# A change to a kernel

A Trainium2 kernel in raw Bass. Each change is traced through the code before it is run; then its result is given, and at the end why.

## The inputs

From the reference program:

~~~python
kernel_name = 'mk_gnn_preln_d4_gnn_r16_9e0f8b'
~~~

The reference program's inputs, by name, type and shape:

~~~text
x: float32 [6250, 96]
src: int32 [100000]
dst: int32 [100000]
L0_gnn_qW: float32 [96, 96]
L0_gnn_kW: float32 [96, 96]
L0_gnn_vW: float32 [96, 96]
L1_gnn_W: float32 [96, 96]
L1_gnn_b: float32 [96]
L3_gnn_W1: float32 [96, 96]
L3_gnn_b1: float32 [96]
L3_gnn_W2: float32 [96, 96]
L3_gnn_b2: float32 [96]
~~~

## The kernel

This version passes the check below. Parts that the changes do not touch are left out, as marked.

~~~python
from contextlib import ExitStack, contextmanager
import concourse.bass as bass
from concourse import mybir
ALU = mybir.AluOpType
ACT = mybir.ActivationFunctionType
AX = mybir.AxisListType
F32, F16, BF16, F8 = mybir.dt.float32, mybir.dt.float16, mybir.dt.bfloat16, mybir.dt.float8e4
I32, U8 = mybir.dt.int32, mybir.dt.uint8
P = 128
NODES, EDGES, D, HEADS = 6250, 100000, 96, 4
DH = D // HEADS
TILES = -(-NODES // P)
LAST = NODES - (TILES - 1) * P
GROUP = 2 * P
GROUPS = -(-NODES // GROUP)
WIDE = GROUPS * GROUP
PAIRS = (TILES + 1) // 2
BTILES = 2 * PAIRS
RUN = 36
CAP = P * RUN
SCAN = 125
COLS = EDGES // SCAN
CHUNK = 5
CHUNKS = GROUPS // CHUNK
AV = D + HEADS + 1
RING = 7
BODIES = TILES // RING
PANEL = TILES * P
# ... lines 29 to 34 left out
class Sig:
    def __init__(self, ctx, nc, name):
        self.sem = ctx.enter_context(nc.semaphore(name))
        self.count = 0
        self.frames = []
    def now(self, more=0):
        value = self.count + more
        for i, per in self.frames:
            if per:
                value = i * per + value
        return self, value
    def by(self, ins, n=1):
        ins.then_inc(self.sem, n)
        self.count += n
        return self.now()
def wait(eng, *tokens):
    for sig, value in tokens:
        if not isinstance(value, int) or value > 0:
            eng.wait_ge(sig.sem, value)
def settle(eng, spare):
    eng.sem_inc(spare.sem, 1)
class Net:
    def __init__(self, nc, ctx):
        self.nc = nc
        self.v, self.a, self.pe, self.pool, self.sp = nc.vector, nc.scalar, nc.tensor, nc.gpsimd, nc.sync
        self.sigs = []
        def sig(name):
            self.sigs.append((name, Sig(ctx, nc, name)))
# ... lines 63 to 68 stand in the diff
        self.used = sig("used")
        self.free = sig("free")
        self.done = sig("done")
        self.ring = [sig(f"ring{r}") for r in range(RING)]
        for s, start in ((self.se, 1), (self.used, RING - 1), (self.free, RING),
                         (self.done, RING)):
            self.pe.sem_inc(s.sem, start)
            s.count = start
    def buf(self, ctx, name, shape, dt):
        return ctx.enter_context(self.nc.sbuf_tensor(name, shape, dt))
    def bank(self, ctx, name, dt=F32):
        return ctx.enter_context(self.nc.psum_tensor(name, [P, 2048 // mybir.dt.size(dt)], dt))
    def V(self, ins):
        return self.sv.by(ins)
    def A(self, ins):
        return self.sa.by(ins)
    def E(self, ins):
        return self.se.by(ins)
    def G(self, ins):
        return self.sg.by(ins)
    def meet(self, *engines):
        own = [(self.v, self.sv), (self.a, self.sa), (self.pe, self.se), (self.pool, self.sg)]
        for e in engines:
            for _, s in own:
                wait(e, s.now())
    @contextmanager
    def loop(self, trips, **per):
        start = {n: s.count for n, s in self.sigs}
        if self.se.frames:
            for e in (self.v, self.a, self.pe, self.pool, self.sp):
                settle(e, self.spare)
        with self.nc.Fori(0, trips) as i:
            for n, s in self.sigs:
                s.frames.append((i, per.get(n, 0)))
            yield i
        found = {n: s.count - start[n] for n, s in self.sigs if s.count != start[n]}
        if found != per:
            raise ValueError(f"increments in one pass: {found}")
        for n, s in self.sigs:
            s.frames.pop()
            s.count = start[n] + trips * per.get(n, 0)
def over(ap, n):
    return ap.unsqueeze(2).to_broadcast([ap.shape[0], ap.shape[1], n])
def under(ap, n):
    return ap.unsqueeze(1).to_broadcast([ap.shape[0], n, ap.shape[1]])
def layernorm_relu(n, s):
    v, a = n.v, n.a
    m, var, rstd = s.col
    n.meet(v, a)
    t = n.V(v.tensor_reduce(m[:], s.X[:], AX.X, ALU.add))
    wait(v, t)
    t = n.V(v.tensor_scalar(m[:], m[:], 1.0 / D, None, ALU.mult))
    wait(v, t)
    t = n.V(v.tensor_tensor(s.H[:], s.X[:], over(m[:], D), ALU.subtract))
    wait(a, t)
    t = n.A(a.square(s.T, s.H[:]))
    wait(v, t)
    t = n.V(v.tensor_reduce(var[:], s.T, AX.X, ALU.add))
    wait(v, t)
    t = n.V(v.tensor_scalar(var[:], var[:], 1.0 / D, EPS_LN, ALU.mult, ALU.add))
    t = inv_sqrt(n, rstd, var, t)
    wait(v, t)
    return n.V(v.scalar_tensor_tensor(s.H[:], s.H[:], 0.0, over(rstd[:], D), ALU.max, ALU.mult))
def inv_sqrt(n, y, x, t):
    wait(n.a, t)
    t = n.A(n.a.sqrt(y[:], x[:]))
# ... lines 135 to 157 stand in the diff
                    wait(pe, moved[j // 4])
                if j >= 4:
                    wait(pe, ends[j - 4])
# ... lines 161 to 264 stand in the diff
        n.V(v.scalar_tensor_tensor(s.idx[:], s.slots[:, 1, :, :], 1.0,
                                   under(base[:], BTILES), ALU.max, ALU.add))
        t = n.V(v.tensor_scalar(s.slotmax[:], s.slots[:, 0, :, :].rearrange("p k g -> p (k g)"), 0.5, None,
                                ALU.is_gt, ALU.add, accum_out=s.full[:]))
        wait(pe, t)
        t = n.E(pe.matmul(pc[0:1, 0:1], s.ones[:, 0:1], s.full[:], start=True, stop=True))
        wait(v, t)
        n.V(v.tensor_copy(s.filled[:], pc[0:1, 0:1]))
        n.meet(v, a, pe, pool)
def attention_and_adjacency(n, s, ctx):
    nc, v, a, pe, pool, sp = n.nc, n.v, n.a, n.pe, n.pool, n.sp
    CP = 2 * CHUNKS
    UP = GROUPS // 2 + 1
    HOT32 = 5
    class Stage:
        def __init__(self, name, per):
            self.sem, self.per = ctx.enter_context(nc.semaphore(name)), per
            pe.sem_inc(self.sem, per)
        def at(self, pair, e):
            return self, pair * self.per + (e + 1 + self.per)
        def by(self, ins):
            ins.then_inc(self.sem, 1)
    hot, turned, copied, wide = (Stage(f"at_{x}", CP) for x in ("hot", "turned", "copied", "wide"))
    queried, scored, clipped, exped = (Stage(f"at_{x}", CP) for x in ("queried", "scored", "clipped", "exped"))
    weighted, summed = Stage("at_weighted", CP), Stage("at_summed", CP)
    q_in, normed, stored = Stage("at_q_in", 2), Stage("at_normed", 2), Stage("at_stored", 2)
    built_c, built_t, out_c, out_t = (Stage(f"at_{x}", 2 * UP) for x in ("built_c", "built_t", "out_c", "out_t"))
    ix = [n.buf(ctx, f"ix{i}", [P, GROUPS], I32) for i in range(2)]
    sd = [n.buf(ctx, f"sd{i}", [P, 2, GROUPS], F32) for i in range(2)]
    q3 = [n.buf(ctx, f"q3_{i}", [P, 3, D], BF16) for i in range(2)]
    kv = [n.buf(ctx, f"kv_{i}", [P, GROUPS, 2 * D], F32) for i in range(2)]
    row = [n.buf(ctx, f"row_{i}", [P, WIDE], F8) for i in range(2)]
    col = [n.buf(ctx, f"col_{i}", [P, 2 * GROUPS, P], F8) for i in range(2)]
    hs = [n.buf(ctx, f"hs{i}", [P, CHUNK, P], BF16) for i in range(2)]
    hd = [n.buf(ctx, f"hd{i}", [P, CHUNK, GROUP], BF16) for i in range(2)]
# ... lines 300 to 306 left out
    pt = n.bank(ctx, "pt", BF16)
    pq = [n.bank(ctx, f"pq{i}") for i in range(2)]
    pr = n.bank(ctx, "pr")
    pa = [n.bank(ctx, f"pa{i}") for i in range(4)]
    def gather(X, b):
        wait(pool, weighted.at(X, CHUNKS * (b + 1) - 1 - CP))
        t = n.G(pool.tensor_copy(ix[b][:], s.idx[:, 2 * X + b, :]))
        wait(pool, t)
        settle(pool, n.spare)
        for g in range(GROUPS):
            pool.indirect_dma_start(kv[b][:, g, :], None, s.kv_d, bass.IndirectOffsetOnAxis(
                ap=ix[b][:, g:g + 1], axis=0)).then_inc(n.kv[b].sem, 16)
    def store(X, b):
        for t in (out_c.at(X, UP * (b + 1) - 1), out_t.at(X, UP * (b + 1) - 1)):
            wait(sp, t)
            settle(sp, n.spare)
        sp.dma_start(s.c_d[2 * X + b, :, :], row[b][:].bitcast(U8)).then_inc(n.row.sem, 16)
        sp.dma_start(s.t_d[2 * X + b, :, :], col[b][:].bitcast(U8).rearrange("p m e -> p (m e)")).then_inc(n.row.sem, 16)
        wait(sp, (n.row, X * 64 + 32 * (b + 1)))
        sp.sem_inc(stored.sem, 1)
    def units(e):
        g1 = (e % CHUNKS + 1) * CHUNK
        return [(g // 2 + UP * (e // CHUNKS), g - g % 2, g % 2 + 1)
                for g in range(g1 - CHUNK, g1) if g % 2 == 1 or g == GROUPS - 1]
    def one_hots(X, e):
        b, k, g0 = e // CHUNKS, e % 2, (e % CHUNKS) * CHUNK
        if g0 == 0:
            wait(v, hot.at(X, e - 1))
            t = n.V(v.tensor_copy(sd[b][:], s.slots[:, :, 2 * X + b, :]))
            wait(v, t)
        wait(v, queried.at(X, e - 2), wide.at(X, e - 2))
        for g in range(CHUNK):
            v.tensor_scalar(hs[k][:, g, :], s.count1[:, 0:P], sd[b][:, 0, g0 + g:g0 + g + 1], None, ALU.is_equal)
            t = v.tensor_scalar(hd[k][:, g, :], s.count1[:], sd[b][:, 1, g0 + g:g0 + g + 1], None, ALU.is_equal)
        hot.by(t)
    def turn(X, e):
        wait(pe, hot.at(X, e), copied.at(X, e - 1))
# ... lines 344 to 346 left out
    def copy_turned(X, e):
        wait(a, turned.at(X, e), queried.at(X, e - 2))
        copied.by(a.activation(hsT[e % 2][:].rearrange("p g e -> p (g e)"), pt[:, 0:CHUNK * P], ACT.Copy))
    def copy_wide(X, e):
        wait(a, hot.at(X, e), summed.at(X, e - HOT32))
        wide.by(a.activation(hs32[e % HOT32][:], hs[e % 2][:], ACT.Copy))
    def copy_q(X, b):
        wait(a, queried.at(X, CHUNKS * (b + 1) - 1 - CP))
        q_in.by(a.activation(q3[b][:], s.q3[:, 2 * X + b, :, :], ACT.Copy))
    def query(X, e):
        b, k = e // CHUNKS, e % 2
        wait(pe, copied.at(X, e), scored.at(X, e - 2))
        if e % CHUNKS == 0:
            wait(pe, q_in.at(X, b))
        for g in range(CHUNK):
            for part in range(3):
                t = pe.matmul(pq[k][:, g * D:(g + 1) * D], hsT[k][:, g, :], q3[b][:, part, :],
                              start=part == 0, stop=part == 2)
        queried.by(t)
    def build(X, e):
        k, b, g0 = e % 2, e // CHUNKS, (e % CHUNKS) * CHUNK
        for g in range(CHUNK):
            at = g0 + g
            u, half = at // 2 + UP * b, at % 2
            last = half == 1 or at == GROUPS - 1
            bc, bt = pa[2 * (u % 2)], pa[2 * (u % 2) + 1]
            if half == 0:
                wait(pe, out_c.at(X, u - 2), out_t.at(X, u - 2))
            t = pe.matmul(bc[:, half * GROUP:(half + 1) * GROUP], hs[k][:, g, :], hd[k][:, g, :], start=True, stop=True)
            if last:
                built_c.by(t)
            for m in range(2):
                t = pe.matmul(bt[:, half * GROUP + m * P:half * GROUP + (m + 1) * P],
# ... lines 380 to 382 left out
    def evacuate_c(X, e):
        b = e // CHUNKS
        if e % CHUNKS == 0:
            wait(v, stored.at(X, b - 2))
        for u, g, count in units(e):
            wait(v, built_c.at(X, u), out_c.at(X, u - 1))
# ... lines 389 to 392 left out
    def evacuate_t(X, e):
        b = e // CHUNKS
        if e % CHUNKS == 0:
            wait(a, stored.at(X, b - 2))
        for u, g, count in units(e):
            wait(a, built_t.at(X, u))
# ... lines 399 to 401 left out
    def score(X, e):
        b, k, g0 = e // CHUNKS, e % 2, (e % CHUNKS) * CHUNK
        if g0 == 0:
            wait(v, (n.kv[b], X * (16 * GROUPS) + 16 * GROUPS))
        wait(v, queried.at(X, e), clipped.at(X, e - 2), exped.at(X, e - 2))
# ... lines 407 to 409 left out
        wait(v, scored.at(X, e))
# ... lines 411 to 413 left out
    def exponent(X, e):
        k = e % 2
        wait(a, clipped.at(X, e), summed.at(X, e - 2))
        exped.by(a.activation(wv[k][:, :, D:D + HEADS], sc[k][:].rearrange("p (g h) -> p g h", h=HEADS), ACT.Exp))
    def weigh(X, e):
        b, k, g0 = e // CHUNKS, e % 2, (e % CHUNKS) * CHUNK
        wait(v, exped.at(X, e))
# ... lines 421 to 424 left out
    def total(X, e):
        b, k, g0 = e // CHUNKS, e % 2, (e % CHUNKS) * CHUNK
        wait(pe, weighted.at(X, e), wide.at(X, e))
        if g0 == 0:
            wait(pe, normed.at(X, b - 1))
# ... lines 430 to 433 left out
    def normalize(X, e):
        b = e // CHUNKS
        wait(v, summed.at(X, e), normed.at(X, b - 2))
# ... lines 437 to 442 left out
        wait(v, n.sv.now())
        normed.by(v.tensor_copy(s.odeg[:, bass.ds(2 * X + b, 1)], pr[:, AV - 1:AV]))
    def step(X, c, first=False):
# ... lines 446 to 476 left out
        step(0, c, first=True)
# ... lines 478 to 487 left out
    for sig in n.kv:
        sig.count += 16 * GROUPS * PAIRS
    n.meet(v, a, pe, pool, sp)
    for e in (v, a, pe, pool, sp):
        wait(e, (n.row, 64 * PAIRS), normed.at(PAIRS - 1, 1), out_t.at(PAIRS - 1, 2 * UP - 1))
    t = n.V(v.tensor_reduce(s.most[:], most[:], AX.X, ALU.max))
    n.meet(v, a, pe, pool, sp)
def aggregate(n, s, ps, panels, U, cols, finish):
    pe, sp = n.pe, n.sp
    mat = s.t_d if panels else s.c_d
    if not panels:
        wait(sp, n.done.now())
    def body(i):
        used0, free0, done0 = n.used.now(), n.free.now(), n.done.now()
        for r in range(RING):
            if panels or r == RING - 1:
                wait(sp, (n.done, done0[1] + (r + 1) - RING))
            else:
                wait(sp, (n.used, used0[1] + (r + 1) - (RING - 1)))
            settle(sp, n.spare)
            slot = s.ring[:, r, :]
            if panels:
                src = mat[RING * i + r, :, 0:PANEL]
                n.ring[r].by(sp.dma_start(slot, src), 16)
            else:
                src = mat[r * RING:(r + 1) * RING, :, bass.ds(i * (RING * P), RING * P)].rearrange("t p e -> p t e")
                n.ring[r].by(sp.dma_start(slot.rearrange("p (t e) -> p t e", t=RING), src), 16)
        w8 = s.ring[:].bitcast(F8)
        if panels:
            for r in range(RING):
                wait(pe, n.ring[r].now(), (n.free, free0[1] + (r + 1) - RING))
                settle(pe, n.spare)
                w = w8[:, r, :].rearrange("p (k e) -> p k e", e=P)
                for k in range(TILES):
                    t = pe.matmul(ps[r][:, 0:cols], w[:, k, :], U[:, k, 0:cols], start=k == 0, stop=k == TILES - 1)
                t = n.done.by(t)
                finish(i, r, ps[r], t)
        else:
            ends = []
            for r in range(RING):
                wait(pe, n.ring[r].now())
                settle(pe, n.spare)
                w = w8[:, r, :].rearrange("p (t j e) -> p t j e", t=RING, j=RING)
                for q in range(RING):
                    for j in range(RING):
                        if r == 0 and q == 0:
                            wait(pe, (n.free, free0[1] + (j + 1) - RING))
                            settle(pe, n.spare)
                        t = pe.matmul(ps[j][:, 0:cols], w[:, q, j, :], U[:, r * RING + q, 0:cols],
                                      start=r == q == 0, stop=r == q == RING - 1)
                        if r == q == RING - 1:
                            ends.append(n.done.by(t))
                if r < RING - 1:
                    n.used.by(t)
            for j in range(RING):
                finish(i, j, ps[j], ends[j])
# ... lines 544 to 553 left out
def softmax_dense(n, s, ps):
    v, a = n.v, n.a
    t_h = layernorm_relu(n, s)
    with ExitStack() as ctx:
        cols = 4 * D + 1
        U = n.buf(ctx, "u1", [P, TILES, cols], F16)
# ... lines 560 to 570 left out
        def finish(i, j, p_, t):
# ... lines 572 to 590 left out
        body = aggregate(n, s, ps, False, U, cols, finish)
        with n.loop(BODIES, used=RING - 1, free=RING, done=RING, sv=7 * RING, sa=RING,
                    **{f"ring{r}": 16 for r in range(RING)}) as i:
# ... lines 594 to 619 left out
def appnp_dense(n, s, ps):
# ... lines 621 to 623 left out
    with ExitStack() as ctx:
# ... lines 625 to 632 left out
        def finish_into(Un):
            def finish(i, j, p_, t):
# ... lines 635 to 640 left out
                t = n.V(v.scalar_tensor_tensor(uf[j][:], z[j][:], g[:, tile], s.H[:, tile, :].rearrange("p a d -> p (a d)"),
                                               ALU.mult, ALU.add))
                wait(a, t)
                n.A(a.activation(UF[:, tile, :], uf[j][:].unsqueeze(1), ACT.Copy))
                hi = Un[:, tile, 0:D].rearrange("p a d -> p (a d)")
                t = n.A(a.activation(hi, uf[j][:], ACT.Copy))
                wait(v, t)
                t = n.V(v.tensor_tensor(res[j][:], uf[j][:], hi, ALU.subtract))
                wait(a, t)
                n.A(a.activation(Un[:, tile, D:2 * D].rearrange("p a d -> p (a d)"), res[j][:], ACT.Copy, scale=LO))
            return finish
        per = dict(free=RING, done=RING, sv=2 * RING, sa=4 * RING,
                   **{f"ring{r}": 16 for r in range(RING)})
        with n.loop(STEPS // 2, **{k: 2 * BODIES * c for k, c in per.items()}):
            for U, Un in ((Ua, Ub), (Ub, Ua)):
                n.meet(pe)
                body = aggregate(n, s, ps, True, U, 2 * D, finish_into(Un))
                with n.loop(BODIES, **per) as i:
                    n.meet(v, a)
                    body(i)
        n.meet(v, a, pe, n.pool)
        appnp_end(n, s, UF[:])
def gcn_begin(n, s):
    v = n.v
    t_h = layernorm_relu(n, s)
    deg, dinv, g = s.col
    wait(v, t_h)
    t = n.V(v.tensor_scalar(deg[:], s.ideg[:], 1.0, None, ALU.add))
    t = inv_sqrt(n, dinv, deg, t)
    wait(v, t)
    n.V(v.tensor_scalar(g[:], dinv[:], 1.0 / SCALE, None, ALU.mult))
def gcn_dense(n, s, ps):
# ... lines 673 to 676 left out
    with ExitStack() as ctx:
        U = n.buf(ctx, "u3", [P, TILES, 3 * D], F16)
# ... lines 679 to 681 left out
        t = n.V(v.scalar_tensor_tensor(UD[:], s.H[:], SCALE, over(dinv[:], D), ALU.mult, ALU.mult))
# ... lines 683 to 685 left out
        def close(i, j, t, scale):
            tile = bass.ds(RING * i + j, 1)
            wait(v, t)
            t = n.V(v.tensor_tensor(z[j][:], z[j][:], UD[:, tile, :].rearrange("p a d -> p (a d)"), ALU.add))
            wait(v, t)
            n.V(v.tensor_scalar(s.T[:, tile, :].rearrange("p a d -> p (a d)"), z[j][:], scale[:, tile], None, ALU.mult))
        def finish1(i, j, p_, t):
            wait(a, t)
            t = n.A(a.activation(lo[j][:], p_[:, D:2 * D], ACT.Copy, scale=1.0 / LO))
            wait(v, t)
            t = n.free.by(v.tensor_tensor(z[j][:], lo[j][:], p_[:, 0:D], ALU.add))
            close(i, j, t, g)
        n.meet(v, a, pe)
        body = aggregate(n, s, ps, False, U, 2 * D, finish1)
        with n.loop(BODIES, sv=2 * RING, sa=RING, **ring_per) as i:
            n.meet(v, a)
            body(i)
        n.meet(v, a, pe, n.pool)
def gcn_second_dense(n, s, ps):
# ... lines 705 to 707 left out
    with ExitStack() as ctx:
        U = n.buf(ctx, "u4", [P, TILES, 3 * D], BF16)
# ... lines 710 to 712 left out
        t = n.V(v.tensor_tensor(UD[:], s.H[:], over(dinv[:], D), ALU.mult))
        wait(v, t)
        t = n.V(v.tensor_copy(s.T, UD[:]))
        for part in range(3):
            o = U[:, :, part * D:(part + 1) * D]
            wait(a, t)
            t = n.A(a.activation(o, s.T, ACT.Copy))
            if part < 2:
                wait(v, t)
                t = n.V(v.tensor_tensor(s.T, s.T, o, ALU.subtract))
        def finish(i, j, p_, t):
            tile = bass.ds(RING * i + j, 1)
            wait(a, t)
            t = n.A(a.activation(lo[j][:], p_[:, 2 * D:3 * D], ACT.Copy))
            wait(v, t)
            t = n.V(v.tensor_tensor(z[j][:], lo[j][:], p_[:, D:2 * D], ALU.add))
            wait(v, t)
            t = n.free.by(v.tensor_tensor(z[j][:], z[j][:], p_[:, 0:D], ALU.add))
            wait(v, t)
            t = n.V(v.tensor_tensor(z[j][:], z[j][:], UD[:, tile, :].rearrange("p a d -> p (a d)"), ALU.add))
            wait(v, t)
            n.V(v.tensor_scalar(s.T[:, tile, :].rearrange("p a d -> p (a d)"), z[j][:], dinv[:, tile], None, ALU.mult))
        n.meet(v, a, pe)
        body = aggregate(n, s, ps, False, U, 3 * D, finish)
        with n.loop(BODIES, sv=3 * RING, sa=RING, **ring_per) as i:
            n.meet(v, a)
            body(i)
        n.meet(v, a, pe, n.pool)
class Store:
    pass
def add_to_x(n, s):
    def finish(i, j, p_, t):
        x = s.X[:, bass.ds(RING * i + j, 1), :].rearrange("p a d -> p (a d)")
        wait(n.v, t)
        return n.V(n.v.tensor_tensor(x, p_, x, ALU.add))
    return finish
def relu_to_h(n, s):
    def finish(i, j, p_, t):
        wait(n.a, t)
        return n.A(n.a.activation(s.H[:, bass.ds(RING * i + j, 1), :].rearrange("p a d -> p (a d)"), p_, ACT.Relu))
    return finish
def relu_add_to_x(n, s):
    def finish(i, j, p_, t):
        x = s.X[:, bass.ds(RING * i + j, 1), :].rearrange("p a d -> p (a d)")
# ... lines 757 to 779 stand in the diff
        v, a, pe, pool, sp = n.v, n.a, n.pe, n.pool, n.sp
        s = Store()
        s.kv_d = nc.dram_tensor("kv_rows", [NODES, 2 * D], F32).ap()
        s.c_d = nc.dram_tensor("adjacency", [BTILES, P, WIDE], U8).ap()
        s.t_d = nc.dram_tensor("adjacency_t", [BTILES, P, WIDE], U8).ap()
        s.X = n.buf(top, "X", [P, TILES, D], F32)
        s.H = n.buf(top, "H", [P, TILES, D], F32)
        s.R = n.buf(top, "T", [P, BTILES, D], F32)
        s.T = s.R[:, 0:TILES, :]
        s.ident = n.buf(top, "ident", [P, P], F32)
        s.identb = n.buf(top, "identb", [P, P], BF16)
        s.count1 = n.buf(top, "count1", [P, GROUP], BF16)
        s.tri = n.buf(top, "tri", [P, P], BF16)
        s.ones = n.buf(top, "ones", [P, P], F32)
        s.odeg = n.buf(top, "odeg", [P, BTILES], F32)
        s.ideg = n.buf(top, "ideg", [P, TILES], F32)
        s.most = n.buf(top, "most_all", [P, 1], F32)
        s.full = n.buf(top, "full", [P, 1], F32)
        fits = n.buf(top, "fits", [1, 1], I32)
        s.filled = n.buf(top, "filled", [1, 1], F32)
        s.col = [n.buf(top, f"col{i}", [P, TILES], F32) for i in range(3)]
        s.stage = n.buf(top, "stage", [P, RING, D], F32)
        s.aT = n.buf(top, "aT", [P, RING * P], F32)
        wq = n.buf(top, "wq", [D, 3 * D], F32)
        wl = [n.buf(top, f"wl{i}", [D + 1, D], F32) for i in range(3)]
        t = n.V(v.memset(s.X[:, TILES - 1, :], 0.0))
        for i, w in enumerate((qw, kw, vw)):
            sp.dma_start(wq[:, i * D:(i + 1) * D], w).then_inc(n.ld.sem, 16)
        for b_, w, bias in zip(wl, (w1, w31, w32), (b1, b31, b32)):
            sp.dma_start(b_[0:D, :], w).then_inc(n.ld.sem, 16)
            sp.dma_start(b_[D:D + 1, :], bias.rearrange("(a n) -> a n", a=1)).then_inc(n.ld.sem, 16)
        sp.dma_start(s.X[:, 0:TILES - 1, :],
                     x_in[0:NODES - LAST, :].rearrange("(k p) f -> p k f", p=P)).then_inc(n.ld.sem, 16)
        wait(sp, t)
        sp.dma_start(s.X[0:LAST, TILES - 1, :], x_in[NODES - LAST:NODES, :]).then_inc(n.ld.sem, 16)
        n.ld.count += 16 * 11
        t_loaded = n.ld.now()
        n.G(pool.memset(s.ones[:], 1.0))
        n.G(pool.memset(s.ident[:], 0.0))
        t = n.G(pool.iota(s.count1[:], [[1, GROUP]], base=1, channel_multiplier=0,
                          allow_small_or_imprecise_dtypes=True))
        wait(pool, t)
        n.G(pool.affine_select(out=s.ident[:], in_=s.ident[:], compare_op=ALU.not_equal, fill=1.0, base=0,
# ... lines 823 to 854 stand in the diff
            high = n.buf(ctx, "high", [1, 1], F32)
            wait(pe, n.sv.now())
            t = n.E(pe.matmul(pf[0:1, 0:P], s.most[:], s.ident[:], start=True, stop=True))
            wait(v, t)
            t = n.V(v.tensor_reduce(high[:], pf[0:1, 0:P], AX.X, ALU.max))
            wait(v, t)
            t = n.V(v.tensor_scalar(high[:], high[:], EXACT, None, ALU.is_le))
            wait(v, t)
            t = n.V(v.tensor_scalar(s.filled[:], s.filled[:], float(EDGES), None, ALU.is_equal))
            wait(v, t)
            t = n.V(v.tensor_tensor(fits[:], s.filled[:], high[:], ALU.mult))
            for e in (v, a, pe, pool, sp):
                wait(e, t)
            dense = nc.values_load(fits[0:1, 0:1], min_val=0, max_val=1)
            n.meet(v, a, pe, pool, sp)
        before = [sig.count for _, sig in n.sigs]
        with nc.If(dense > 0):
            dense_layers(n, s, wl, out)
        for (_, sig), count in zip(n.sigs, before):
            sig.count = count
        with nc.Else():
            edge_layers(n, s, wq, wl, src_in, dst_in, out)
def add_attention(n, s):
    t = n.V(n.v.tensor_tensor(s.X[:], s.X[:], s.H[:], ALU.add))
    wait(n.v, t)
    n.V(n.v.tensor_tensor(s.X[:], s.X[:], s.T, ALU.add))
def store_x(n, s, out):
    wait(n.sp, n.sv.now())
    n.sp.dma_start(out[0:NODES - LAST, :].rearrange("(k p) f -> p k f", p=P),
                   s.X[:, 0:TILES - 1, :]).then_inc(n.ld.sem, 16)
    n.sp.dma_start(out[NODES - LAST:NODES, :], s.X[0:LAST, TILES - 1, :]).then_inc(n.ld.sem, 16)
    n.ld.count += 32
    wait(n.sp, n.ld.now())
def dense_layers(n, s, wl, out):
    add_attention(n, s)
    with ExitStack() as ctx:
        s.ring = n.buf(ctx, "ring", [P, RING, PANEL], U8)
        with ExitStack() as banks:
            ps = [n.bank(banks, f"sum1_{j}") for j in range(RING)]
            softmax_dense(n, s, ps)
        linear(n, s, "l1", s.T, wl[0], D, True, add_to_x(n, s), sv=RING, sa=3, se=2 * RING)
        with ExitStack() as banks:
            ps = [n.bank(banks, f"sum2_{j}") for j in range(RING)]
            appnp_dense(n, s, ps)
            gcn_dense(n, s, ps)
        linear(n, s, "l3a", s.T, wl[1], D, True, relu_to_h(n, s), sa=3 + RING, se=2 * RING)
        with ExitStack() as banks:
            ps = [n.bank(banks, f"sum3_{j}") for j in range(RING)]
            gcn_second_dense(n, s, ps)
        linear(n, s, "l3b", s.T, wl[2], D, True, relu_add_to_x(n, s), sv=RING, sa=3, se=2 * RING)
    store_x(n, s, out)
class Edges:
    def __init__(self, n, s, ctx, src_in, dst_in):
        self.n, self.s = n, s
        self.src = n.buf(ctx, "e_src", [SCAN, COLS], I32)
        self.dst = n.buf(ctx, "e_dst", [SCAN, COLS], I32)
        self.ix = n.buf(ctx, "e_ix", [SCAN, 2], I32)
        self.rel = n.buf(ctx, "e_rel", [SCAN, 1], F32)
        self.hot = n.buf(ctx, "e_hot", [SCAN, P], F32)
        self.count0 = n.buf(ctx, "e_count0", [SCAN, P], F32)
        self.row = n.buf(ctx, "e_row", [SCAN, 3 * D], F32)
        self.msg = n.buf(ctx, "e_msg", [SCAN, 2 * D + 1], F32)
        self.sc = n.buf(ctx, "e_sc", [SCAN, HEADS], F32)
        self.acc = n.buf(ctx, "e_acc", [P, TILES, 2 * D + 1], F32)
        self.ps = n.bank(ctx, "e_ps")
        self.m_d = n.nc.dram_tensor("e_pairs", [TILES * P, 2 * D + 1], F32).ap()
        self.u_d = n.nc.dram_tensor("e_rows", [TILES * P, D], F32).ap()
        for b, arr in ((self.src, src_in), (self.dst, dst_in)):
            n.sp.dma_start(b[:], arr.rearrange("(p e) -> p e", p=SCAN)).then_inc(n.ld.sem, 16)
        n.ld.count += 32
        n.V(n.v.tensor_scalar(self.count0[:], s.count1[0:SCAN, 0:P], 1.0, None, ALU.subtract))
        wait(n.v, n.ld.now())
        wait(n.pool, n.ld.now())
    def publish(self, table, rows):
        n = self.n
        n.meet(n.sp)
        n.sp.dma_start(table.rearrange("(k p) f -> p k f", p=P), rows).then_inc(n.ld.sem, 16)
        n.ld.count += 16
        for e in (n.v, n.a, n.pool):
            wait(e, n.ld.now())
    def sum(self, loads, key, width, message=None, **per):
# ... lines 936 to 938 left out
        n.meet(v, a, pe, pool)
        n.V(v.memset(acc, 0.0))
        per = {"sv": per.get("sv", 0) + 1 + 3 * TILES, "sa": per.get("sa", 0), "se": TILES,
               "sg": len(loads), "kv0": 16 * len(loads)}
        with n.loop(COLS, **{k: c for k, c in per.items() if c}) as e:
            n.meet(v, a, pe, pool)
            for m, (table, index, into) in enumerate(loads):
                t = n.G(pool.tensor_copy(self.ix[:, m:m + 1], index[:, bass.ds(e, 1)]))
                wait(pool, t)
                settle(pool, n.spare)
                n.kv[0].by(pool.indirect_dma_start(into, None, table, bass.IndirectOffsetOnAxis(
                    ap=self.ix[:, m:m + 1], axis=0)), 16)
            n.V(v.tensor_copy(self.rel[:], key[:, bass.ds(e, 1)]))
            wait(v, n.kv[0].now())
            wait(a, n.kv[0].now())
            wait(pe, n.kv[0].now())
            if message is not None:
                message()
            with n.loop(TILES, sv=3, se=1) as b:
                n.meet(v, pe)
                t = n.V(v.tensor_scalar(self.hot[:], self.count0[:], self.rel[:], None, ALU.is_equal))
                wait(pe, t)
                tp = n.E(pe.matmul(self.ps[:, 0:width], self.hot[:], self.msg[:, 0:width], start=True, stop=True))
                wait(v, t)
                n.V(v.tensor_scalar(self.rel[:], self.rel[:], float(P), None, ALU.subtract))
                wait(v, tp)
                part = acc[:, bass.ds(b, 1), :].rearrange("p a d -> p (a d)")
                n.V(v.tensor_tensor(part, part, self.ps[:, 0:width], ALU.add))
        n.meet(v, a, pe, pool)
def edge_layers(n, s, wq, wl, src_in, dst_in, out):
    v, a, nc = n.v, n.a, n.nc
    with ExitStack() as ctx:
        qkv = n.buf(ctx, "e_all", [P, TILES, 3 * D], F32)
        def keep(i, j, p_, t):
# ... lines 973 to 977 left out
        n.sp.dma_start(q_d.rearrange("(k p) f -> p k f", p=P), qkv[:]).then_inc(n.ld.sem, 16)
        n.ld.count += 16
        for e in (v, a, n.sp, n.pool):
            wait(e, n.ld.now())
    with ExitStack() as ctx:
        E = Edges(n, s, ctx, src_in, dst_in)
        E.q_d = q_d
        kv = n.buf(ctx, "e_kv", [SCAN, 3 * D], F32)
        wide = n.buf(ctx, "e_wide", [P, TILES, 2 * D + 1], F32)
        def attend():
            q, k, val = E.row[:, 0:D], kv[:, D:2 * D], kv[:, 2 * D:3 * D]
# ... lines 989 to 1034 left out
        with n.loop(STEPS, sv=1 + COLS * (1 + 3 * TILES) + 2, se=COLS * TILES, sg=COLS, kv0=16 * COLS, ld=16):
# ... lines 1036 to 1044 left out
        for name, w, finish, per in (("e_l3a", wl[1], relu_to_h, dict(sa=3 + RING)),
                                     ("e_l3b", wl[2], relu_add_to_x, dict(sv=RING, sa=3))):
# ... lines 1047 to 1058 left out
def kernel(**inputs):
# ... lines 1060 to 1064 left out
    for name in _INS:
        arr = np.ascontiguousarray(inputs[name])
# ... lines 1067 to 1073 left out
~~~

## The check

Each version is built for the chip and then run in the instruction-level simulator with its race detector on. The run must end, and the outputs must be finite and agree with the reference within bounds. A version can fail by a data race, a semaphore race, a deadlock, NaN or inf, wrong values, a read of memory that it has not written, or a refusal by the build. The simulator fills memory that was never written with NaN and refuses most reads of bytes that still belong to an earlier tile.

## Change 1, to the kernel above

~~~diff
--- before.py
+++ after.py
@@ -63,6 +63,7 @@
             return self.sigs[-1][1]
         self.sv, self.sa, self.se, self.sg = sig("sv"), sig("sa"), sig("se"), sig("sg")
         self.ld = sig("ld")
+        self.eg = sig("eg")
         self.kv = [sig("kv0"), sig("kv1")]
         self.row = sig("row")
         self.spare = Sig(ctx, nc, "spare")
@@ -135,23 +136,26 @@
     wait(n.v, t)
     return n.V(n.v.reciprocal(y[:], y[:]))
 def linear(n, s, name, src, w, cols, bias, finish, **per):
-    a, pe, nc = n.a, n.pe, n.nc
+    a, pe = n.a, n.pe
     rows_in = D + 1 if bias else D
     n.meet(n.v, a, pe, n.pool)
     with ExitStack() as ctx:
         tr = [n.bank(ctx, f"{name}_tr{i}") for i in range(2)]
         mm = [n.bank(ctx, f"{name}_mm{i}") for i in range(4)]
-        with n.loop(BODIES, **per) as i:
-            n.meet(n.v, a, pe)
-            t = n.A(a.activation(s.stage[:], src[:, bass.ts(i, RING), :], ACT.Copy))
-            wait(pe, t)
+        def stage(i):
+            n.A(a.activation(s.stage[:], src[:, bass.ds(RING * i, RING), :], ACT.Copy))
+        def body(i, more):
+            wait(pe, n.sa.now(), n.sv.now())
+            before = n.se.now()
             moved = []
             for j in range(RING):
                 t = n.E(pe.transpose(tr[j // 4][0:D, (j % 4) * P:(j % 4 + 1) * P], s.stage[:, j, :], s.ident[:]))
                 if j in (3, RING - 1):
-                    wait(a, t)
+                    wait(a, before, t)
                     moved.append(n.A(a.activation(s.aT[0:D, (j // 4) * 4 * P:(j + 1) * P],
                                                   tr[j // 4][0:D, 0:(j % 4 + 1) * P], ACT.Copy)))
+            if more:
+                stage(i + 1)
             ends = []
             for j in range(RING):
                 if j in (0, 4):
@@ -161,104 +165,123 @@
                 o = mm[j % 4][:, 0:cols]
                 t = n.E(pe.matmul(o, s.aT[0:rows_in, j * P:(j + 1) * P], w[0:rows_in, 0:cols], start=True, stop=True))
                 ends.append(finish(i, j, o, t))
+        stage(0)
+        with n.loop(BODIES - 1, **per) as i:
+            body(i, True)
+        body(BODIES - 1, False)
     n.meet(n.v, a, pe, n.pool)
-def bucket_edges(n, s, src_in, dst_in):
-    v, a, pe, pool, sp, nc = n.v, n.a, n.pe, n.pool, n.sp, n.nc
+def load_edges(n, s, src_in, dst_in):
+    v, pe, sp = n.v, n.pe, n.sp
     with ExitStack() as ctx:
         dall = n.buf(ctx, "dall", [SCAN, COLS], I32)
         below = n.buf(ctx, "below", [SCAN, GROUPS], F32)
         junk = n.buf(ctx, "junk", [SCAN, COLS], BF16)
         first_f = n.buf(ctx, "first_f", [1, GROUPS], F32)
         first = n.buf(ctx, "first", [1, GROUPS], I32)
-        es = n.buf(ctx, "es", [P, GROUPS, RUN], I32)
-        ed = n.buf(ctx, "ed", [P, GROUPS, RUN], I32)
+        pc = n.bank(ctx, "pc")
+        sp.dma_start(dall[:], dst_in.rearrange("(p e) -> p e", p=SCAN)).then_inc(n.eg.sem, 16)
+        n.eg.count += 16
+        wait(v, n.eg.now())
+        for g in range(GROUPS):
+            t = n.V(v.tensor_scalar(junk[:], dall[:], float(g * GROUP), None, ALU.is_lt, ALU.add,
+                                    accum_out=below[:, g:g + 1]))
+            wait(v, t)
+        wait(pe, t)
+        t = n.E(pe.matmul(pc[0:1, 0:GROUPS], s.ones[0:SCAN, 0:1], below[:], start=True, stop=True))
+        wait(v, t)
+        t = n.V(v.tensor_scalar(first_f[:], pc[0:1, 0:GROUPS], float(EDGES - CAP), None, ALU.min))
+        wait(v, t)
+        t = n.V(v.tensor_copy(first[:], first_f[:]))
+        wait(sp, t)
+        for g in range(GROUPS):
+            at = sp.value_load(first[0:1, g:g + 1], min_val=0, max_val=EDGES - CAP)
+            for buf_, arr in ((s.es, src_in), (s.ed, dst_in)):
+                sp.dma_start(buf_[:, g, :], arr[bass.ds(at, CAP)].rearrange("(p r) -> p r", p=P)).then_inc(n.eg.sem, 16)
+        n.eg.count += 32 * GROUPS
+    return n.eg.now()
+def bucket_edges(n, s):
+    v, a, pe, pool = n.v, n.a, n.pe, n.pool
+    with ExitStack() as ctx:
         ti = n.buf(ctx, "ti", [P, GROUPS, RUN], I32)
         base = n.buf(ctx, "base", [P, GROUPS], F32)
         valid = n.buf(ctx, "valid", [P, GROUPS, RUN], F32)
         tile1 = n.buf(ctx, "tile1", [P, GROUPS, RUN], F32)
         sloc = n.buf(ctx, "sloc", [P, GROUPS, RUN], F32)
         dloc = n.buf(ctx, "dloc", [P, GROUPS, RUN], F32)
-        keep = n.buf(ctx, "keep", [P, TILES, RUN], BF16)
-        bt = n.buf(ctx, "bt", [P, TILES, RUN], BF16)
-        seen = n.buf(ctx, "seen", [P, TILES, RUN], BF16)
-        prod = n.buf(ctx, "prod", [P, TILES, RUN], F32)
+        keep = n.buf(ctx, "keep", [P, TILES, RUN + 1], BF16)
+        bt = [n.buf(ctx, f"bt{k}", [P, TILES, RUN + 1], BF16) for k in range(2)]
+        seen = n.buf(ctx, "seen", [P, TILES, RUN + 1], BF16)
+        vals = [n.buf(ctx, f"vals{k}", [P, RUN, 2, TILES], BF16) for k in range(2)]
+        prod = n.buf(ctx, "prod", [P, TILES, RUN], BF16)
         rank = n.buf(ctx, "rank", [P, RUN], F32)
         onerank = n.buf(ctx, "onerank", [P, RUN, P], BF16)
-        vals = n.buf(ctx, "vals", [P, RUN, 2, TILES], BF16)
-        pc = n.bank(ctx, "pc")
-        pp = n.bank(ctx, "pp")
+        pc = n.bank(ctx, "pc2")
+        pp = [n.bank(ctx, f"pp{k}") for k in range(2)]
         po = n.bank(ctx, "po")
-        sp.dma_start(dall[:], dst_in.rearrange("(p e) -> p e", p=SCAN)).then_inc(n.ld.sem, 16)
-        n.ld.count += 16
-        wait(v, n.ld.now())
-        for g in range(GROUPS):
-            t = n.V(v.tensor_scalar(junk[:], dall[:], float(g * GROUP), None, ALU.is_lt, ALU.add,
-                                    accum_out=below[:, g:g + 1]))
-            wait(v, t)
-        wait(pe, t)
-        t = n.E(pe.matmul(pc[0:1, 0:GROUPS], s.ones[0:SCAN, 0:1], below[:], start=True, stop=True))
-        wait(v, t)
-        t = n.V(v.tensor_scalar(first_f[:], pc[0:1, 0:GROUPS], float(EDGES - CAP), None, ALU.min))
-        wait(v, t)
-        t = n.V(v.tensor_copy(first[:], first_f[:]))
-        wait(sp, t)
-        for g in range(GROUPS):
-            at = sp.value_load(first[0:1, g:g + 1], min_val=0, max_val=EDGES - CAP)
-            for buf_, arr in ((es, src_in), (ed, dst_in)):
-                sp.dma_start(buf_[:, g, :], arr[bass.ds(at, CAP)].rearrange("(p r) -> p r", p=P)).then_inc(n.ld.sem, 16)
-        n.ld.count += 32 * GROUPS
         t = n.G(pool.iota(base[:], [[GROUP, GROUPS]], base=0, channel_multiplier=0,
                           allow_small_or_imprecise_dtypes=True))
         wait(v, t)
         t = n.V(v.memset(keep[:], 1.0))
         wait(v, t)
         n.V(v.memset(keep[:, :, 0:1], 0.0))
-        wait(v, n.ld.now())
-        t = n.V(v.tensor_tensor(dloc[:], ed[:], over(base[:], RUN), ALU.subtract))
+        t = n.V(v.tensor_tensor(dloc[:], s.ed[:], over(base[:], RUN), ALU.subtract))
         wait(v, t)
         t = n.V(v.tensor_scalar(valid[:], dloc[:], float(GROUP - 1), None, ALU.is_le))
         wait(v, t)
         t = n.V(v.scalar_tensor_tensor(valid[:], dloc[:], 0.0, valid[:], ALU.is_ge, ALU.mult))
         wait(v, t)
         n.V(v.tensor_scalar(dloc[:], dloc[:], 1.0, None, ALU.add))
-        t = n.V(v.tensor_scalar(ti[:], es[:], P - 1, None, ALU.bitwise_and))
+        t = n.V(v.tensor_scalar(ti[:], s.es[:], P - 1, None, ALU.bitwise_and))
         wait(v, t)
         t = n.V(v.tensor_scalar(sloc[:], ti[:], 1.0, None, ALU.add))
         wait(v, t)
-        t = n.V(v.tensor_scalar(ti[:], es[:], 7, None, ALU.logical_shift_right))
+        t = n.V(v.tensor_scalar(ti[:], s.es[:], 7, None, ALU.logical_shift_right))
         wait(v, t)
         t = n.V(v.scalar_tensor_tensor(tile1[:], ti[:], 1.0, valid[:], ALU.add, ALU.mult))
-        number = s.count1[:, 0:TILES]
+        n.meet(v, a, pe, pool)
         flat = "p k r -> p (k r)"
-        with n.loop(GROUPS, sv=5 + RUN, sg=2, se=1 + RUN, sa=1) as g:
-            n.meet(v, a, pe, pool)
-            t_b = n.V(v.tensor_tensor(bt[:], over(number, RUN), under(tile1[:, g, :], TILES), ALU.is_equal))
-            wait(v, t_b)
-            wait(pool, t_b)
+        def count(g, k):
+            of_g = bass.ds(g, 1)
+            n.meet(v, pool)
+            t = n.V(v.tensor_tensor(bt[k][:, :, 1:RUN + 1], over(s.count1[:, 0:TILES], RUN),
+                                    under(tile1[:, of_g, :].rearrange("p g r -> p (g r)"), TILES), ALU.is_equal))
+            wait(pool, t)
             for i, val in enumerate((sloc, dloc)):
-                t_vals = n.G(pool.tensor_tensor(vals[:, :, i, :], bt[:].rearrange("p k r -> p r k"),
-                                                over(val[:, g, :], TILES), ALU.mult))
-            t = n.V(v.tensor_tensor_scan(seen[:].rearrange(flat), keep[:].rearrange(flat), bt[:].rearrange(flat), 0.0,
+                t_vals = n.G(pool.tensor_tensor(vals[k][:, :, i, :], bt[k][:, :, 1:RUN + 1].rearrange("p k r -> p r k"),
+                                                over(val[:, of_g, :].rearrange("p g r -> p (g r)"), TILES), ALU.mult))
+            wait(pe, t, n.sa.now())
+            for r in range(RUN):
+                t = pe.matmul(pp[k][:, 0:TILES], s.tri[:], bt[k][:, :, 1 + r], start=r == 0, stop=r == RUN - 1)
+            t = n.E(t)
+            wait(a, t)
+            return t_vals, n.A(a.activation(bt[k][:, :, 0], pp[k][:, 0:TILES], ACT.Copy))
+        def place(g, k, t_vals, t_before):
+            wait(v, t_before, n.sv.now(), n.se.now())
+            t = n.V(v.tensor_tensor_scan(seen[:].rearrange(flat), keep[:].rearrange(flat), bt[k][:].rearrange(flat), 0.0,
                                          ALU.mult, ALU.add))
-            wait(pe, t)
-            t = n.E(pe.matmul(pp[:, 0:TILES], s.tri[:], seen[:, :, RUN - 1], start=True, stop=True))
-            wait(v, t)
-            t = n.V(v.tensor_tensor(prod[:], seen[:], over(pp[:, 0:TILES], RUN), ALU.add))
-            wait(v, t)
-            t = n.V(v.tensor_tensor(prod[:], prod[:], bt[:], ALU.mult))
+            wait(v, t)
+            t = n.V(v.tensor_tensor(prod[:], seen[:, :, 1:RUN + 1], bt[k][:, :, 1:RUN + 1], ALU.mult))
             wait(v, t)
             t = n.V(v.tensor_reduce(rank[:], prod[:].rearrange("p k r -> p r k"), AX.X, ALU.add))
             wait(v, t)
             for r in range(RUN):
                 t = n.V(v.tensor_scalar(onerank[:, r, :], s.count1[:, 0:P], rank[:, r:r + 1], None, ALU.is_equal))
                 if r == 0:
-                    wait(pe, t_vals)
+                    wait(pe, t_vals, n.sa.now())
                 wait(pe, t)
-                te = n.E(pe.matmul(po[:, 0:2 * TILES], onerank[:, r, :], vals[:, r, :, :].rearrange("p i k -> p (i k)"),
+                te = n.E(pe.matmul(po[:, 0:2 * TILES], onerank[:, r, :], vals[k][:, r, :, :].rearrange("p i k -> p (i k)"),
                                    start=r == 0, stop=r == RUN - 1))
             wait(a, te)
-            n.A(a.activation(s.slots[:, :, 0:TILES, g],
-                             po[:, 0:2 * TILES].rearrange("p (i k) -> p i k", i=2), ACT.Copy))
+            n.A(a.activation(s.slots[:, :, 0:TILES, bass.ds(g, 1)],
+                             po[:, 0:2 * TILES].rearrange("p (i k) -> p i k", i=2).unsqueeze(3), ACT.Copy))
+        count(0, 0)
+        with n.loop((GROUPS - 1) // 2, sv=2 * (4 + RUN), sg=4, se=2 * (1 + RUN), sa=4) as i:
+            was = n.sg.now(), n.sa.now()
+            now = count(2 * i + 1, 1)
+            place(2 * i, 0, *was)
+            count(2 * i + 2, 0)
+            place(2 * i + 1, 1, *now)
+        place(GROUPS - 1, 0, n.sg.now(), n.sa.now())
         n.meet(v, a, pe, pool)
         t = n.V(v.tensor_scalar(base[:], base[:], -1.0, None, ALU.add))
         wait(v, t)
@@ -757,23 +780,23 @@
         wait(n.v, t)
         return n.V(n.v.scalar_tensor_tensor(x, p_, 0.0, x, ALU.max, ALU.add))
     return finish
-def split_q_keep_kv(n, s, kvall, qf):
+def keep_tile(n, into):
     def finish(i, j, p_, t):
-        tile = bass.ds(RING * i + j, 1)
-        v, a = n.v, n.a
-        wait(v, t, n.sv.now())
-        n.V(v.tensor_copy(kvall[:, tile, :].rearrange("p a d -> p (a d)"), p_[:, D:3 * D]))
-        t_read = n.V(v.tensor_copy(qf[:], p_[:, 0:D]))
-        t = t_read
-        for part in range(3):
-            o = s.q3[:, tile, part, :].rearrange("p a d -> p (a d)")
-            wait(v, t)
-            t = n.V(v.tensor_copy(o, qf[:]))
+        wait(n.v, t)
+        return n.V(n.v.tensor_copy(into[:, bass.ds(RING * i + j, 1), :].rearrange("p a d -> p (a d)"), p_))
+    return finish
+def split_q(n, s, q):
+    half = TILES // 2
+    parts = [slice(0, half), slice(half, TILES)]
+    at = [n.sv.now()] * 2
+    for part in range(3):
+        for h, tiles in enumerate(parts):
+            wait(n.a, at[h])
+            at[h] = n.A(n.a.activation(s.q3[:, tiles, part, :], q[:, tiles, :], ACT.Copy))
+        for h, tiles in enumerate(parts):
             if part < 2:
-                wait(v, t)
-                t = n.V(v.tensor_tensor(qf[:], qf[:], o, ALU.subtract))
-        return t_read
-    return finish
+                wait(n.v, at[h])
+                at[h] = n.V(n.v.tensor_tensor(q[:, tiles, :], q[:, tiles, :], s.q3[:, tiles, part, :], ALU.subtract))
 def gnn(nc, x_in, src_in, dst_in, qw, kw, vw, w1, b1, w31, b31, w32, b32, out):
     with ExitStack() as top:
         n = Net(nc, top)
@@ -823,32 +846,37 @@
                                pattern=[[-1, P]], channel_multiplier=1))
         t_const = n.G(pool.affine_select(out=s.tri[:], in_=s.ones[:], compare_op=ALU.is_gt, fill=0.0, base=0,
                                          pattern=[[1, P]], channel_multiplier=-1))
-        wait(v, t_const, t_loaded)
+        wait(v, t_const)
         n.V(v.tensor_copy(s.identb[:], s.ident[:]))
         n.V(v.memset(s.aT[D:D + 1, :], 1.0))
         wait(pe, t_const, t_loaded)
         wait(a, t_loaded)
-        layernorm_relu(n, s)
         with ExitStack() as ctx:
             s.q3 = n.buf(ctx, "q3", [P, BTILES, 3, D], BF16)
             s.slots = n.buf(ctx, "slots", [P, 2, BTILES, GROUPS], F32)
             s.idx = n.buf(ctx, "idx", [P, BTILES, GROUPS], I32)
             s.slotmax = n.buf(ctx, "slotmax", [P, BTILES * GROUPS], BF16)
-            n.V(v.memset(s.q3[:, TILES:BTILES, :, :], 0.0))
-            n.V(v.memset(s.slots[:, :, TILES:BTILES, :], 0.0))
             with ExitStack() as c2:
-                kvall = n.buf(c2, "kvall", [P, TILES, 2 * D], F32)
-                qf = n.buf(c2, "qf", [P, D], F32)
-                linear(n, s, "qkv", s.H, wq, 3 * D, False, split_q_keep_kv(n, s, kvall, qf),
-                       sv=7 * RING, sa=3, se=2 * RING)
-                wait(sp, n.sv.now())
-                sp.dma_start(s.kv_d[0:NODES - LAST, :].rearrange("(k p) f -> p k f", p=P),
-                             kvall[:, 0:TILES - 1, :]).then_inc(n.ld.sem, 16)
-                sp.dma_start(s.kv_d[NODES - LAST:NODES, :], kvall[0:LAST, TILES - 1, :]).then_inc(n.ld.sem, 16)
-                n.ld.count += 32
-                for e in (v, pool, sp, a):
-                    wait(e, n.ld.now())
-            bucket_edges(n, s, src_in, dst_in)
+                s.es = n.buf(c2, "es", [P, GROUPS, RUN], I32)
+                s.ed = n.buf(c2, "ed", [P, GROUPS, RUN], I32)
+                t_edges = load_edges(n, s, src_in, dst_in)
+                wait(v, t_loaded)
+                layernorm_relu(n, s)
+                n.V(v.memset(s.q3[:, TILES:BTILES, :, :], 0.0))
+                n.V(v.memset(s.slots[:, :, TILES:BTILES, :], 0.0))
+                with ExitStack() as c3:
+                    qkv = n.buf(c3, "qkv", [P, TILES, 3 * D], F32)
+                    linear(n, s, "qkv", s.H, wq, 3 * D, False, keep_tile(n, qkv), sv=RING, sa=3, se=2 * RING)
+                    wait(sp, n.sv.now())
+                    sp.dma_start(s.kv_d[0:NODES - LAST, :].rearrange("(k p) f -> p k f", p=P),
+                                 qkv[:, 0:TILES - 1, D:3 * D]).then_inc(n.ld.sem, 16)
+                    sp.dma_start(s.kv_d[NODES - LAST:NODES, :], qkv[0:LAST, TILES - 1, D:3 * D]).then_inc(n.ld.sem, 16)
+                    n.ld.count += 32
+                    split_q(n, s, qkv[:, :, 0:D])
+                    for e in (v, pool, sp, a):
+                        wait(e, n.ld.now(), t_edges)
+                    n.meet(v, a, pe, pool)
+                bucket_edges(n, s)
             attention_and_adjacency(n, s, ctx)
         with ExitStack() as ctx:
             pf = n.bank(ctx, "pf")
~~~

### Trace

1. Hunks in order.
 - Net: new semaphore `eg`.
 - `linear`: `s.stage` filled one body ahead; six looped bodies plus one peeled; the per-trip meet removed.
 - `load_edges`: split out, with buffers `dall, below, junk, first_f, first`, bank `pc`, and `s.es`/`s.ed` filled on `eg`.
 - `bucket_edges`: double-buffered `bt`, `vals`, `pp`; column 0 of `bt` carries the prefix; bf16 `prod`; loop of pairs.
 - `keep_tile` and `split_q` replace `split_q_keep_kv`.
 - `gnn`: `load_edges` moved before the layernorm; `kvall`/`qf` replaced by `qkv` in scope c3; es/ed in c2.

2. `linear`, counts. TILES = 49, RING = 7, BODIES = 7. One looped body gives se 7+7 = 14, sa 2 moves + 1 stage = 3, sv 7 for a VectorE finish. These match `sv=RING, sa=3, se=2 * RING`; `relu_to_h` gives sa 3+7. The peeled body gives no stage and sits outside the check. `stage(i + 1)` reaches at most i = 5, so tiles 42..48: in bounds.

3. `linear`, ordering. Can stage(i+1) overwrite `s.stage` before the transposes finish? ACT has already passed `wait(a, before, t)` with t of transpose 6, and the Trainium skill's TensorE page says matmuls complete in program order. Closed. Is `s.aT` overwritten while earlier matmuls read it? `before` covers them. Are `tr` and `mm[0..3]` rewritten early? `wait(pe, n.sa.now(), n.sv.now())` covers the moves and whichever engine finishes. VectorE no longer meets, but each finish waits its matmul's t and writes its own tile.

4. `load_edges`, counts. GROUPS = 25. `eg` is 16 after `dall`, then 16 + 32·25 = 816. VectorE waits for 16; the 50 later DMAs are issued only after SP has waited for `first`, which VectorE writes after that wait. No foreign increment can satisfy 16. PE reads `s.ones` after `wait(pe, t_const, t_loaded)`.

5. Waits that left with the moved block. The old code had `wait(v, n.ld.now())` right after the 50 DMAs, so VectorE could go on only when SP had issued them all, hence after every `sp.value_load(first[0:1, g:g + 1], ...)`. Now `load_edges` ends with `return n.eg.now()`, and its ExitStack frees `first` with no engine having waited. The first wait on `t_edges` is `wait(e, n.ld.now(), t_edges)`, after the whole qkv `linear`. Which writes come between, and do they land on `first`?

6. Addresses. c2 allocates es and ed. Above them come dall 3200 B, below 100, junk 1600, first_f 100, first 100: `first` begins about 5000 B above ed, apart from padding. They are released and c3 allocates `qkv`, 49·288·4 = 56448 B per partition, as the next SBUF tensor. With scoped allocation it starts where `dall` started, so it covers `first` on partition 0. One tile of qkv is 1152 B, so 5000 B lies in tile 4, written by `keep_tile` in trip 0, j = 4.

7. Is that VectorE write ordered after SP's 25 loads? VectorE's waits between are: `wait(v, t_loaded)` (ld 176, DMAs issued before `load_edges`); layernorm's meet on sv, sa, se, sg; `linear`'s meet on the same four; and `wait(n.v, t)` on se. ACT, PE and Pool never wait on `eg` before this either. SP's only signals after its first load are the `eg` increments, and nobody waits for them. So the SP read of `first` and the VectorE write of `qkv` have no ordering path. In time the layernorm probably gives SP enough slack, so values need not go wrong, but nothing orders them. Could loop entry order them? The code synchronises around loops with `n.meet`, and no printed line makes `nc.Fori` a barrier; that remains unseen. The other freed buffers (`dall`, `below`, `junk`, `first_f`) are touched by the DMA VectorE waited for, by VectorE, and by PE, all covered by the meet.

8. `bucket_edges`, counts. count gives sv 1, sg 2, se 1, sa 1; place gives sv 3+36, se 36, sa 1. Per trip sv 80 = 2·(4+36), sg 4, se 74, sa 4: matches. Twelve trips place groups 0..23 and count up to 24; the tail places 24.

9. `bucket_edges`, hazards. Trip 0: `was` is taken before count(1,1), so place(0,0) waits for bt[0] column 0 and vals[0]. `wait(v, t_before, n.sv.now(), n.se.now())` protects `onerank` and `seen`; `wait(pe, t_vals, n.sa.now())` protects `po`. count(2,0) rewrites bt[0]/vals[0] after `n.meet(v, pool)`, which includes se from place(0). `pp[k]` is rewritten after sa. ACT writes bt[k] column 0 while Pool may read columns 1..36: different bytes. Column 0 is first read by the scan, after that ACT write.

10. Values. At column 0 keep is 0, so the scan restarts at the prefix and adds the running count: rank as before. About 4096 edges per group over 49 tiles is near 84 per pair, so integers below 256 stay exact in bf16. `prod` holds the same integers, and the reduce writes F32.

11. `split_q`. Each half alternates ACT copy and VectorE subtract with waits on `at[h]`. The kv DMA reads columns D:3D while VectorE writes 0:D: disjoint. `kv_d` sources were written before `wait(sp, n.sv.now())`. c3 closes after the ld/t_edges waits and a meet. Operands are legal: Pool touches only SBUF, and PSUM is read by ACT and VectorE.

12. Space. Persistent about 68 KB, q3/slots/idx/slotmax 46 KB, es/ed 7 KB, then qkv 56 KB or bucket buffers about 60 KB: near 181 KB of about 208 KiB. PSUM peaks at six banks in `linear`, four in `bucket_edges`.

13. Weighing. Counts, values, space and the pipelined waits hold. The one open place is `first`: freed at the end of `load_edges`, loaded by SP, and overwritten by VectorE through `qkv` with no wait on `eg` before. A detector that follows SP's register loads would be expected to report it during the qkv `linear`. The doubt is whether such loads are tracked and whether `Fori` orders engines. The forecast is a data race.

Verdict before the run: it fails with a data race (chance of passing: 42 in 100).

### Result

The version failed with a data race.

~~~text
RaceCondition: Single-core race (core 0)
WRITE(qkv) without proper synchronization with prior op READ(first) which is SP_sequencer instruction #19, but this WRITE is only synchronized with SP_sequencer instructions through #18.
Prior Instruction I-140 :  SP TensorLoad wait:S[sv]>=30 out=[R[SP_tmp_load_first_139]] in=[dt.int32@first_set:[[25, 1], [1, 1]]] 
Current Instruction I-633 : DVE TensorCopy out=[dt.float32@qkv_set:R[DVE_tmp_640][[14112, 128], [1, 288]]] in=[dt.float32@qkv_mm0_set:[[512, 128], [1, 288]]]  update:S[sv]++1
~~~

## Trying a fix

Step 7 found this fault. I-140 is SP's TensorLoad of `first`, SP instruction #19; I-633 is the VectorE copy into `qkv`, synchronized only through #18. `first` has to outlive `load_edges` until engines wait on `t_edges`; allocating it in c2 keeps the overlap.

~~~diff
--- before.py
+++ after.py
@@ -178,5 +178,5 @@
         junk = n.buf(ctx, "junk", [SCAN, COLS], BF16)
         first_f = n.buf(ctx, "first_f", [1, GROUPS], F32)
-        first = n.buf(ctx, "first", [1, GROUPS], I32)
+        first = s.first
         pc = n.bank(ctx, "pc")
         sp.dma_start(dall[:], dst_in.rearrange("(p e) -> p e", p=SCAN)).then_inc(n.eg.sem, 16)
@@ -860,4 +860,5 @@
                 s.es = n.buf(c2, "es", [P, GROUPS, RUN], I32)
                 s.ed = n.buf(c2, "ed", [P, GROUPS, RUN], I32)
+                s.first = n.buf(c2, "first", [1, GROUPS], I32)
                 t_edges = load_edges(n, s, src_in, dst_in)
                 wait(v, t_loaded)
~~~

`qkv` now starts above `first`. The bytes are reused only after c2 closes, when VectorE, ACT and Pool have waited for `eg` at 816, which needs all 50 DMAs, each issued after its SP load. No count changes, and the space grows by about 100 bytes per partition before padding. The remaining risk is a later fault that this race hid, in the paired bucket loop or a left-out finish; a pass is likelier. Chance of passing: 80 in 100.

The patched version passed the check.

The run confirms that the race on `first` is gone and that no second fault shows under the check; the patched version was not run on a chip. It cures the fault: the bytes stay reserved past the `t_edges` wait, until c2 closes. The try's "has to outlive" is too strict: a VectorE wait, before the `qkv` writes, on a signal that follows SP's last load would order them too. No wait is added and the overlap of edge loads, layernorm and `linear` remains; `first` only stays allocated longer. `values_load(fits[0:1, 0:1], ...)` reads a buffer of the outer scope and needs no mending.

## Why change 1 failed

The deciding rule is the message's: a write has to be ordered after the earlier read of the same bytes, and a register load by SP counts as such a read. The removed `wait(v, n.ld.now())` protected the old code, because it held VectorE until the DMAs issued after those loads had landed.

The Trainium skill's big-picture page says engines run in parallel and unsynced access to one memory is a real hazard, so a chip could load a wrong offset (not run).

The trace in hindsight. The forecast was right. Step 5 decided it, by listing the wait that left with the moved block, and the conclusions of steps 6 and 7 hold. Two details are loose: the old wait of step 5 stood after an iota and two memsets rather than right after the DMAs, and step 7's list leaves out the layernorm's own waits, which are on `sv` and `sa` and bring no order with SP's loads. Recounted: 816 for `eg`, 176 for `ld`, 14/3/7 in `linear`, 80/74/4/4 in `bucket_edges`, and about 181 KB.

The two doubts of step 13 are settled: the detector tracks the SP load, and `nc.Fori` did not order it, since the reported copy has a register address as in the loop. Step 7's "probably gives SP enough slack" was a guess about time that no run shows. Step 10's edge density rests on the inputs. The patched version passed with the counts and the paired bucket loop unchanged.

To carry over. When a block that reads a scoped buffer is hoisted and its completion wait is left behind, check that the next write of the freed bytes is ordered, directly or through other engines, after the last read has finished, register loads by SP included; otherwise keep the buffer allocated until such an order exists.
